# A change to a kernel

A Trainium2 kernel in raw Bass. Each change is traced through the code before it is run; then its result is given, and at the end why.

## The inputs

From the reference program:

~~~python
kernel_name = 'mk_gnn_resnorm_d2_gnn_r8_460da1'
~~~

The reference program's inputs, by name, type and shape:

~~~text
x: float32 [12500, 64]
src: int32 [400000]
dst: int32 [400000]
edge_attr_3: float32 [400000, 3]
L0_gnn_g: float32 [64, 192]
L0_gnn_mu: float32 [3, 3]
L0_gnn_sigma: float32 [3, 3]
L0_gnn_root_w: float32 [64, 64]
L0_gnn_bias: float32 [64]
L1_gnn_W_self1: float32 [64, 64]
L1_gnn_W_neigh1: float32 [64, 64]
L1_gnn_b1: float32 [64]
L1_gnn_W_self2: float32 [64, 64]
L1_gnn_W_neigh2: float32 [64, 64]
L1_gnn_b2: float32 [64]
~~~

## The kernel

This version passes the check below. Parts that the changes do not touch are left out, as marked.

~~~python
from contextlib import ExitStack
import concourse.bass as bass
from concourse import mybir
F32 = mybir.dt.float32
I32 = mybir.dt.int32
F16 = mybir.dt.float16
BF16 = mybir.dt.bfloat16
ALU = mybir.AluOpType
ACT = mybir.ActivationFunctionType
AX_X = mybir.AxisListType.X
P = 128
D = 64
K = 3
A = 3
LN_EPS = 1e-5
SIGMA_EPS = 1e-14
NT = 98
KB = 32
W = 4
JW = P // W
NU = JW // 2
RU = 4
U = 4
CB = KB // U
HB = NT // 2
HP = NT + 1
GW = NT * W
CW = HP * W
NW = NT * JW
AW = K * D + 1
TW = 3 * D
PK = 4096
DT = 2
T4 = 16
TM = 48
NI = (T4 - DT - 1) // 2
QC = DT + 1 + 6 * NI + 3
QM = QC + TM - T4
ORDER = list(range(DT + 1)) \
# ... lines 40 to 43 left out
LP = AT2 + 8
RE = 13896
ROWS = (1, 2, 1, 0)
RB = sum(ROWS)
T_WIN, T_B0, T_CHUNK, T_TILES, T_XT = 0, 11, 12, 12 + U, 12 + U + U // 2
PO = 256
T_X = T_XT + 1
TW_ = T_X + 2 * JW + 2
LW = JW // 2
BIG = float(1 << 23)
PIECES = 14
PARTS = ((0, 26), (26, 24), (50, 24), (74, 24))
def gnn_kernel(nc, x, src, dst, attr, g, mu, sigma, root_w, bias, w_self1, w_neigh1, b1,
               w_self2, w_neigh2, b2, out):
    N = x.shape[0]
    E = src.shape[0]
    NB = NT * KB
    GE = KB * P
    FULL = E // GE
    REST = E - FULL * GE
    LAST = N - (NT - 1) * P
    EVEN = FULL // 16 * 16
    PAD = NT * P - 1
    assert FULL == NT - 1 and 0 < REST < GE and REST % P == 0 and 0 < LAST < P and PAD >= N
    count = [nc.dram_tensor(f"count{k}", [3, n, P, NT, P], BF16).ap() for k, (_, n) in enumerate(PARTS)]
    idx_d = nc.dram_tensor("idx_d", [P, NB], I32).ap()
    cols_d = nc.dram_tensor("cols_d", [4, P, NB], F32).ap()
    tab_d = nc.dram_tensor("tab_d", [NT, TW_], I32).ap()
    win_d = nc.dram_tensor("win_d", [NT, JW], I32).ap()
    with ExitStack() as ctx:
        def sb(name, shape, dt=F32):
            return ctx.enter_context(nc.sbuf_tensor(name, shape, dt))
        def sem(name):
            return ctx.enter_context(nc.semaphore(name))
# ... lines 78 to 85 left out
        o = 2 * KB * D
        wgath = rE[:, o:o + 2 * CB * AW].rearrange("p (s b a) -> p s b a", s=2, a=AW)
        o += 2 * CB * AW
        onehot = rE[:, o:o + 2 * CB * P].rearrange("p (s b n) -> p s b n", s=2, n=P)
        o += 2 * CB * P
        comp = rE[:, o:o + RU * 4 * CW // 2].bitcast(F16).rearrange("p (r b c) -> p r b c", r=2 * RU, b=2)
        o_lo = o + RU * 4 * CW // 2
# ... lines 93 to 173 left out
        zero = sb("zero", [P, 2 * P], BF16)
        local = sb("local", [P, CB])
        bound = sb("bound", [P, NT])
        rcnt = tri
        bias_t = sb("bias_t", [P, 3, D])
        w0 = sb("w0", [P, 2, D])
        w1 = sb("w1", [P, D])
        w2 = sb("w2", [P, D])
        stat = sb("stat", [P, 4, NT])
        eps_t = sb("eps_t", [P, 1])
        bmx = sb("bmx", [P, KB])
        bmn = sb("bmn", [P, KB])
        sca = sb("sca", [P, 2, KB])
        scb = sb("scb", [P, 2, KB])
        top = sb("top", [P, 2])
        rowa = sb("rowa", [1, 2, P])
        rowb = sb("rowb", [1, 2, P])
        wi = sb("wi", [P, 2, KB], I32)
        wf = sb("wf", [P, 2, KB])
        cf = sb("cf", [P, 2, U])
        ci = sb("ci", [P, 2, U], I32)
        both, behind2, merged_i, parts_i, parts = sca, bmx, winw, wi, wf
        win_p = bmn
        pw = [ctx.enter_context(nc.psum_tensor(f"pw{i}", [P, 2, 512], F32)) for i in range(4)]
        pb = [pw[i // 2][:, i % 2, :] for i in range(8)]
        pu = [pw[0], pw[1], pw[3]]
        sums = pb[4:6]
        extra = pb[6]
        s_load = {k: sem(f"s_load_{k}") for k in ("src", "dst", "attr")}
        s_pad = sem("s_pad")
        s_const = sem("s_const")
        s_pre = sem("s_pre")
        s_wt = sem("s_wt")
        s_v = sem("s_v")
        s_nat = [sem(f"s_nat{f}") for f in range(5)]
        s_tr = sem("s_tr")
        s_evv = sem("s_evv")
        s_eva = sem("s_eva")
        s_sq = sem("s_sq")
        s_top = sem("s_top")
        s_hit = sem("s_hit")
        s_same = sem("s_same")
        a_mrg = sem("a_mrg")
        s_hist = sem("s_hist")
        s_pre_t = sem("s_pre_t")
        s_tile = sem("s_tile")
        s_tabw = sem("s_tabw")
        s_src = sem("s_src")
        s_out0 = sem("s_out0")
        s_outw = sem("s_outw")
        s_tabs = sem("s_tabs")
        s_bound = sem("s_bound")
        s_cfg = sem("s_cfg")
        s_root = sem("s_root")
        s_tick = [sem(f"s_tick{k}") for k in range(5)]
        a_idx = [sem(f"a_idx{s}") for s in range(2)]
        a_col = sem("a_col")
        a_g = [[sem(f"a_g{s}{u}") for u in range(U)] for s in range(2)]
        a_wg = sem("a_wg")
        a_wgd = sem("a_wgd")
        a_land = sem("a_land")
        a_loc = sem("a_loc")
        a_oh = [sem(f"a_oh{s}") for s in range(2)]
        a_comb = [sem(f"a_comb{s}") for s in range(2)]
        a_add = sem("a_add")
        a_base = sem("a_base")
        a_chunk = sem("a_chunk")
        a_list = sem("a_list")
        a_hand = sem("a_hand")
        a_ones = sem("a_ones")
        a_pair = sem("a_pair")
        a_used = sem("a_used")
        a_evac = sem("a_evac")
        a_bnd = sem("a_bnd")
        a_st = [sem(f"a_st{s}") for s in range(2)]
        f_tab = sem("f_tab")
        x_rdy = sem("x_rdy")
        x_used = sem("x_used")
        x_add = sem("x_add")
        f_dig = sem("f_dig")
        f_st = [sem(f"f_st{k}") for k in range(len(PARTS))]
        f_step = sem("f_step")
        f_done = sem("f_done")
        e_clr = sem("e_clr")
        e_x = sem("e_x")
        e_xc = sem("e_xc")
        e_res = sem("e_res")
        e_cat = sem("e_cat")
        e_tr = sem("e_tr")
        e_ca = sem("e_ca")
        e_mm = sem("e_mm")
        e_z = sem("e_z")
        e_y = sem("e_y")
        e_st = sem("e_st")
        e_sd = sem("e_sd")
        e_T = sem("e_T")
        e_nrm = sem("e_nrm")
        d_ld = [[sem(f"d_ld{s}{h}") for h in range(2)] for s in range(2)]
        d_fr = [[sem(f"d_fr{s}{h}") for h in range(2)] for s in range(2)]
        dn = [{k: sem(f"d{n}_{k}") for k in ("sum", "cat", "tr", "ca", "mm", "post", "sd", "out0", "out1", "T")}
              for n in range(2)]
        d_st = sem("d_st")
        d_var = sem("d_var")
        block = ctx.enter_context(nc.Block())
        FIELDS = 5
        nats = [src_nat, dst_nat] + [w_nat[:, k, :] for k in range(K)]
        stages = [src_st, dst_col] + [wst[:, k, :] for k in range(K)]
        QUADS = KB // 4
        def evacuate(eng, n, done):
            f, q = divmod(n, QUADS)
            eng.wait_ge(s_tr, n + 1)
            o = stages[f].rearrange("p (g k) -> p k g", k=KB)[:, 4 * q:4 * q + 4, :]
            i = pb[n % 4][:, 0:4 * NT].rearrange("p (k g) -> p k g", k=4)
            (eng.copy if eng is nc.scalar else eng.tensor_copy)(o, i).then_inc(done, 1)
        def on_act(n):
            return n < 2 * QUADS or n % 2 == 1
        def done_act(n):
            return sum(on_act(m) for m in range(n + 1))
        def done_dve(n):
            return sum(not on_act(m) for m in range(n + 1))
        FIX = {n: f for f, n in enumerate(sorted({n for _, n in PARTS}))}
        assert len(FIX) == 2
        MU_DONE, ID_DONE, H_DONE = 1, 4, 7
        NORM = ((11, 0, 28), (18, 28, 56), (25, 56, 84), (27, 84, NT))
        def loaded(eng, row, lo, hi, names):
            return nc.values_load_multi_w_load_instructions(
                row, engines=[eng], min_val=lo, max_val=hi,
                skip_runtime_bounds_check_because="the tables hold counts of the shapes")[1]
        @block.sync
        def _(sp):
            sp.wait_ge(s_pad, 1)
            for flat, nat, name in ((src, src_nat, "src"), (dst, dst_nat, "dst")):
                sp.dma_start(nat[0:EVEN, :].bitcast(I32), flat[0:EVEN * GE].rearrange("(g e) -> g e", e=GE)).then_inc(s_load[name], 16)
                for q in range(EVEN, NT):
                    n = GE if q < FULL else REST
                    sp.dma_start(nat[q:q + 1, 0:n].bitcast(I32).rearrange("o (k e) -> o k e", e=P),
                                 flat[q * GE:q * GE + n].rearrange("(o k e) -> o k e", o=1, e=P)).then_inc(s_load[name], 16)
            sp.wait_ge(s_eva, QUADS)
            sp.dma_start(idx_d, src_st).then_inc(s_src, 16)
            sp.wait_ge(s_eva, 2 * QUADS)
            sp.dma_start(cols_d[0], dst_col).then_inc(s_out0, 16)
            sp.wait_ge(s_src, 16)
            def load_idx(q):
                at = ORDER[q] * KB
                sp.dma_start(idx[:, q % 2, :], idx_d[:, at:at + KB]).then_inc(a_idx[q % 2], 16)
            def load_cols(q):
                s, at = q % 2, ORDER[q] * KB
                sp.wait_ge(a_col, q * 32 + 1)
                sp.dma_start(cols[:, s], cols_d.rearrange("f p b -> p f b")[:, :, at:at + KB]).then_inc(a_col, 16)
                sp.dma_start(tab[0:1, s * TW_:(s + 1) * TW_], tab_d[ORDER[q]:ORDER[q] + 1, :]).then_inc(a_col, 16)
            for q in range(2):
                load_idx(q)
            for k in range(K):
                sp.dma_start(w0[(k % 2) * D:(k % 2) * D + D, k // 2, :], g[:, k * D:(k + 1) * D]).then_inc(s_wt, 16)
            sp.dma_start(w0[D:2 * D, 1, :], root_w).then_inc(s_wt, 16)
            sp.dma_start(w1[0:D, :], w_self1).then_inc(s_wt, 16)
            sp.dma_start(w1[D:2 * D, :], w_neigh1).then_inc(s_wt, 16)
            sp.dma_start(w2[0:D, :], w_self2).then_inc(s_wt, 16)
            sp.dma_start(w2[D:2 * D, :], w_neigh2).then_inc(s_wt, 16)
            sp.wait_ge(s_tabw, 1)
            sp.dma_start(tab_d, tabw[0:NT, :]).then_inc(s_tabs, 16)
            sp.dma_start(win_d, winw[0:NT, :]).then_inc(s_tabs, 16)
            for k in range(K):
                sp.wait_ge(s_eva, done_act((k + 3) * QUADS - 1))
                sp.wait_ge(s_evv, done_dve((k + 3) * QUADS - 1))
                sp.dma_start(cols_d[1 + k], wst[:, k, :]).then_inc(s_outw, 16)
            sp.wait_ge(s_outw, 16 * K)
            sp.wait_ge(s_out0, 16)
            sp.wait_ge(s_tabs, 32)
            sp.sem_inc(a_col, 1)
            for q in range(2):
                load_cols(q)
            for u in range(U):
                sp.wait_ge(a_g[0][u], 16 * CB)
            load_idx(2)
            def tile_of(c, t):
                return c.rearrange("t p h n -> p t h n")[:, bass.ds(t, 1)]
            for s in range(2):
                sp.sem_inc(a_st[s], 1)
            for q in range(NT):
                part = max(k for k, (base, _) in enumerate(PARTS) if ORDER[q] >= base)
                sp.wait_ge(a_bnd, q + 1)
                if q + 2 < NT:
                    sp.wait_ge(a_list, q + 1)
                    load_cols(q + 2)
                if q + 1 < NT:
                    for u in range(U):
                        sp.wait_ge(a_g[1 - q % 2][u], 16 * CB * ((q + 1) // 2 + 1))
                if q + 3 < NT:
                    load_idx(q + 3)
                sp.wait_ge(a_evac, q * NU + (NU + 2))
                sp.dma_start(tile_of(count[part][0], ORDER[q] - PARTS[part][0]), stage[:, q % 2, None, 0:NT, :]).then_inc(a_st[q % 2], 16)
            sp.wait_ge(e_clr, 1)
            sp.dma_start(x_all[:, 0:NT - 1, :], x[0:(NT - 1) * P, :].rearrange("(t p) d -> p t d", p=P)).then_inc(e_x, 16)
            sp.dma_start(x_all[0:LAST, NT - 1, :], x[(NT - 1) * P:N, :]).then_inc(e_x, 16)
            sp.wait_ge(s_cfg, 5)
            planes = sp.value_load(cfg[0:1, 2:3], min_val=1, max_val=3)
            pieces = sp.value_load(cfg[0:1, 4:5], min_val=1, max_val=PIECES)
            tiles = {n: sp.value_load(cfg[0:1, f:f + 1], min_val=1, max_val=n) for n, f in FIX.items()}
            fixed = sp.alloc_register("fixed")
            sp.reg_mov(fixed, 1)
            sent = [sp.alloc_register(f"sent{part}") for part in range(len(PARTS))]
            for part, (base, n) in enumerate(PARTS):
                sp.reg_mov(sent[part], 1)
                with sp.Fori(0, tiles[n], 1) as c:
                    v = nc.s_assert_within(sp.snap(c - tiles[n] + n, min_val=0, max_val=n - 1), 0, n - 1,
                                           skip_runtime_bounds_check_because="the last tiles of a part")
                    sp.dma_start(ftab[0:1, :], win_d[bass.ds(v + base, 1), :]).then_inc(f_tab, 16)
                    sp.wait_ge(f_dig, sp.snap(fixed, min_val=1, max_val=NT + 1))
                    sp.sem_inc(s_tick[4], 1)
                    with sp.Fori(0, pieces, 1) as pc:
                        for k in range(2):
                            sp.dma_start(
                                tile_of(count[part][1 + k], v)[:, :, bass.ds(pc * (NT // PIECES), NT // PIECES), :],
                                stage[:, k, None, bass.ds(pc * (NT // PIECES), NT // PIECES), :]).then_inc(f_st[part], 16)
                        sp.reg_add(sent[part], sent[part], 32)
                    sp.reg_add(fixed, fixed, 1)
            for s in range(2):
                sp.wait_ge(a_st[s], 1 + 16 * (NT // 2))
            for part in range(len(PARTS)):
                sp.wait_ge(f_st[part], sp.snap(sent[part], min_val=1, max_val=1 << 24))
                sp.sem_inc(s_tick[4], 1)
            free = [sp.alloc_register(f"free{s}") for s in range(2)]
            for s in range(2):
                sp.reg_mov(free[s], 1)
            def load_counts(part, t, s):
                with sp.Fori(0, planes, 1) as pl:
                    for h in range(2):
                        sp.wait_ge(d_fr[s][h], sp.snap(free[s], min_val=1, max_val=6 * NT))
                        sp.dma_start(ring[:, s, None, None, h * HB:(h + 1) * HB, :],
                                     count[part].rearrange("l t p h n -> p l t h n")[:, bass.ds(pl, 1), bass.ds(t, 1), h * HB:(h + 1) * HB, :]
                                     ).then_inc(d_ld[s][h], 16)
                    sp.reg_add(free[s], free[s], 1)
            for _ in range(2):
                for part, (base, n) in enumerate(PARTS):
                    with sp.Fori(0, n // 2, 1) as i:
                        for s in range(2):
                            load_counts(part, i * 2 + s, s)
            for s in range(2):
                sp.wait_ge(dn[1][f"out{s}"], 16 * (NT // 2) + 16)
        @block.gpsimd
        def _(pool):
            pool.iota(iota[:], [[1, P]], base=0, channel_multiplier=0, allow_small_or_imprecise_dtypes=True).then_inc(s_const, 1)
            pool.wait_ge(s_const, 1)
            pool.iota(pidx[:], [[1, 1]], base=0, channel_multiplier=1, allow_small_or_imprecise_dtypes=True).then_inc(s_const, 1)
            pool.wait_ge(s_const, 2)
            pool.iota(iperm[:], [[1, NT], [NT, W]], base=0, channel_multiplier=0, allow_small_or_imprecise_dtypes=True).then_inc(s_const, 1)
            pool.wait_ge(s_const, 3)
            pool.iota(tile128[:], [[P, NT]], base=0, channel_multiplier=0, allow_small_or_imprecise_dtypes=True).then_inc(s_const, 1)
            pool.wait_ge(s_const, 4)
            pool.iota(tile_g[:], [[-GW * JW, NT]], base=0, channel_multiplier=0, allow_small_or_imprecise_dtypes=True).then_inc(s_const, 1)
            pool.wait_ge(s_const, 5)
            pool.iota(win_g[:], [[-GW, JW]], base=0, channel_multiplier=0, allow_small_or_imprecise_dtypes=True).then_inc(s_const, 1)
            pool.wait_ge(s_v, H_DONE)
            pool.wait_ge(s_src, 16)
            pool.sem_inc(a_wg, 2 * U)
            pool.sem_inc(a_wgd, 2 * U)
            with pool.Fori(0, NT // 2, 1) as i:
                for s in range(2):
                    pool.wait_ge(a_idx[s], 16 * (i + 1))
                    for u in range(U):
                        pool.wait_ge(a_wg, 2 * U * i + (U * s + u + 1))
                        pool.sem_inc(s_tick[1], 1)
                        pool.wait_ge(a_wgd, 2 * U * i + (U * s + u + 1))
                        pool.sem_inc(s_tick[1], 1)
                        for b in range(CB):
                            pool.indirect_dma_start(
                                out=gath[:, s, u * CB + b, :], out_offset=None, in_=x,
                                in_offset=bass.IndirectOffsetOnAxis(ap=idx[:, s, u * CB + b:u * CB + b + 1], axis=0),
                            ).then_inc(a_g[s][u], 16)
                        if u == U - 1:
                            pool.wait_ge(a_g[s][u], 16 * CB * (i + 1))
                            pool.sem_inc(s_tick[1], 1)
        @block.scalar
        def _(act):
            act.dma_start(musig[:, 0, :], mu.rearrange("k a -> (k a)").partition_broadcast(P)).then_inc(s_pre, 16)
            act.dma_start(musig[:, 1, :], sigma.rearrange("k a -> (k a)").partition_broadcast(P)).then_inc(s_pre, 16)
            act.wait_ge(s_pad, 2)
            act.dma_start(attr_nat[0:EVEN], attr[0:EVEN * GE, :].rearrange("(g e) a -> g e a", e=GE)).then_inc(s_load["attr"], 16)
            for q in range(EVEN, NT):
                n = GE if q < FULL else REST
                act.dma_start(attr_nat[q:q + 1, 0:n, :].rearrange("o (k e) a -> o k (e a)", e=P),
                              attr[q * GE:q * GE + n, :].rearrange("(o k e) a -> o k (e a)", o=1, e=P)).then_inc(s_load["attr"], 16)
            for j, b in enumerate((bias, b1, b2)):
                act.dma_start(bias_t[:, j, :], b.partition_broadcast(P)).then_inc(s_wt, 16)
            for n in range(2 * QUADS):
                evacuate(act, n, s_eva)
            act.wait_ge(s_load["attr"], 16 * (NT - EVEN + 1))
            act.wait_ge(s_v, MU_DONE)
            for j in range(K * A):
                if j:
                    act.wait_ge(s_sq, 2 * j)
                act.activation(sq_nat, attr_nat[:, :, j % A], ACT.Square,
                               bias=consts[0:NT, 0, j:j + 1]).then_inc(s_sq, 1)
            act.wait_ge(s_sq, 2 * K * A)
            for k in range(K):
                act.activation(w_nat[:, k, :], w_nat[:, k, :], ACT.Exp).then_inc(s_nat[2 + k], 1)
            for n in range(2 * QUADS, FIELDS * QUADS):
                if on_act(n):
                    evacuate(act, n, s_eva)
            act.sem_inc(a_evac, 2)
            act.sem_inc(a_chunk, 2)
            def rows(s, u, v):
                for b in range(sum(ROWS[:v]), sum(ROWS[:v + 1])):
                    bb = u * CB + b
                    for k in range(K):
                        ins = act.activation(wgath[:, u % 2, b, k * D:(k + 1) * D], gath[:, s, bb, :], ACT.Copy,
                                             scale=cols[:, s, 1 + k, bb:bb + 1])
                    if b == RB - 1:
                        ins.then_inc(a_wg, 1)
            places = [act.alloc_register(f"place{k}") for k in range(T_B0)]
            def copied(m, s, part=None):
                if not part:
                    act.wait_ge(a_mrg, m * 8 + 2)
                    act.sem_inc(s_tick[2], 1)
                    act.load(places, tab[0:1, s * TW_:s * TW_ + T_B0])
                for j in range(JW) if part is None else range(8 * part, 8 * part + 8):
                    v = act.snap(places[T_WIN + j // 3], min_val=0, max_val=(1 << 24) - 1)
                    at = nc.s_assert_within(act.snap(v // PO ** (j % 3) % PO, min_val=0, max_val=AT2), 0, AT2,
                                            skip_runtime_bounds_check_because="the tables hold places of two columns")
                    ins = act.copy(both[:, :, j], gm[:, bass.ds(at, 2)])
                if part is None or part == 3:
                    ins.then_inc(a_mrg, 1)
            def windows(i, s, last=False, merged=None, m=None):
                act.wait_ge(a_st[s], 16 * i + 1)
                act.sem_inc(s_tick[2], 1)
                for u in range(U):
                    ahead = u < U - 1 or not last
                    s2, u2 = (s, u + 1) if u < U - 1 else (1 - s, 0)
                    i2 = i if (u < U - 1 or s == 0) else i + 1
                    if ahead:
                        act.wait_ge(a_chunk, 2 * U * i + (U * s + u + 2))
                        act.sem_inc(s_tick[2], 1)
                        if u2 == 0:
                            act.wait_ge(a_col, 64 * i2 + (32 * s2 + 33))
                            act.sem_inc(s_tick[2], 1)
                        act.wait_ge(a_g[s2][u2], 16 * CB * (i2 + 1))
                        act.sem_inc(a_land, 1)
                    for jj in range(4):
                        j = 4 * u + jj
                        act.wait_ge(a_used, 2 * NU * i + (s * NU + j + RU + 1))
                        act.copy(stage[:, s, :, j * 2 * W:(j + 1) * 2 * W].rearrange("p h (w n) -> p w h n", w=2),
                                 pu[j % 3][:, :, 0:CW].rearrange("p w (h n) -> p w h n", n=W)).then_inc(a_evac, 1)
                        if ahead:
                            rows(s2, u2, jj)
                        if merged == "run" and j == NU - 4:
                            copied(m, 1 - s)
                        if merged == "parts" and 7 <= j < 11:
                            copied(m, 1 - s, j - 7)
            act.wait_ge(a_ones, 1)
            act.wait_ge(a_col, 33)
            act.wait_ge(a_g[0][0], 16 * CB)
            act.sem_inc(a_land, 1)
            for v in range(4):
                rows(0, 0, v)
            windows(0, 0)
            windows(0, 1)
            windows(1, 0, False, "parts", 0)
            with act.Fori(0, NI, 1) as i:
                windows(i * 3 + 1, 1)
                windows(i * 3 + 2, 0, False, "parts", i * 4 + 1)
                windows(i * 3 + 2, 1, False, "parts", i * 4 + 2)
                windows(i * 3 + 3, 0)
                windows(i * 3 + 3, 1, False, "parts", i * 4 + 3)
                windows(i * 3 + 4, 0, False, "parts", i * 4 + 4)
            windows(QC // 2 - 2, 1)
            windows(QC // 2 - 1, 0, False, "parts", 4 * NI + 1)
            windows(QC // 2 - 1, 1)
            with act.Fori(0, (QM - QC) // 2 - 1, 1) as i:
                for s in range(2):
                    windows(i + QC // 2, s)
            windows(QM // 2 - 1, 0)
            windows(QM // 2 - 1, 1, False, "run", QM - TM)
            with act.Fori(0, (NT - QM) // 2 - 1, 1) as i:
                for s in range(2):
                    windows(i + QM // 2, s, False, "parts", i * 2 + (QM - TM + 1 + s))
            windows(NT // 2 - 1, 0, False, "parts", NT - 1 - TM)
            windows(NT // 2 - 1, 1, True)
            def deviation_of(b, lo, hi):
                act.wait_ge(e_st, b + 1)
                act.activation(stat[:, 2, lo:hi], stat[:, 1, lo:hi], ACT.Sqrt, bias=eps_t[:], scale=1.0 / D).then_inc(e_sd, 1)
            def rows_of(c):
                s, n = c % 2, min(4, NT - 4 * c)
                act.copy(cat0[:, s, 0:n, K * D:2 * P], x_all[:, 4 * c:4 * c + n, :]).then_inc(e_xc, 1)
            act.wait_ge(e_x, 32)
            act.wait_ge(f_done, 1)
            rows_of(0)
            rows_of(1)
            for c in range(25):
                s, n = c % 2, min(4, NT - 4 * c)
                act.wait_ge(e_tr, c + 1)
                if c >= 2:
                    act.wait_ge(e_mm, c - 1)
                for h in range(2):
                    ins = act.copy(catT0[:, s, h, 0:n, :], pb[2 * s + h][:, 0:n * P].rearrange("p (t q) -> p t q", q=P))
                ins.then_inc(e_ca, 1)
                if c + 2 < 25:
                    rows_of(c + 2)
                for b, (at, lo, hi) in enumerate(NORM):
                    if c == at:
                        deviation_of(b, lo, hi)
                act.wait_ge(e_z, c + 1)
                if c >= 2:
                    act.wait_ge(e_res, c - 1)
                act.activation(y0[:, s, 0:n, :], z0[:, s, 0:n, :], ACT.Silu).then_inc(e_y, 1)
            for b, (at, lo, hi) in enumerate(NORM):
                if at >= 25:
                    deviation_of(b, lo, hi)
            for n in range(2):
# ... lines 583 to 586 left out
                def transposed(t, s):
                    act.wait_ge(m["tr"], t + 3)
                    act.wait_ge(m["mm"], t + 1)
                    act.copy(catT[:, s, :], pb[2 + s][:, 0:P]).then_inc(m["ca"], 1)
                def deviation(t, s, last=False):
                    act.wait_ge(d_var, t + 1)
                    act.activation(sd, bag[:, 1:2], ACT.Sqrt, bias=eps_t[:], scale=1.0).then_inc(m["sd"], 1)
                    act.wait_ge(m["post"], t + 3)
                    if last:
                        act.dma_start(out[(NT - 1) * P:N, :], ot[0:LAST, s, :]).then_inc(m[f"out{s}"], 16)
                    else:
                        act.dma_start(out[bass.ds(t * P, P), :], ot[:, s, :]).then_inc(m[f"out{s}"], 16)
                transposed(0, 0)
# ... lines 600 to 610 left out
        def _(pe):
            pe.wait_ge(s_v, ID_DONE)
            waits = {0: s_nat[0], 1: s_nat[1], 2: s_nat[2], 3: s_nat[3], 4: s_nat[4]}
            def field(f):
                pe.wait_ge(waits[f], 1)
                for q in range(QUADS):
                    n = f * QUADS + q
                    if n >= 4:
                        pe.wait_ge(s_eva, done_act(n - 4))
                        if done_dve(n - 4):
                            pe.wait_ge(s_evv, done_dve(n - 4))
                    for j in range(4):
                        t = pe.transpose(pb[n % 4][:, j * NT:(j + 1) * NT],
                                         nats[f][:, (4 * q + j) * P:(4 * q + j + 1) * P], ident[0:NT, 0:NT])
                    t.then_inc(s_tr, 1)
# ... lines 626 to 665 left out
            def part_of(word, c, size, top):
                v = pe.snap(word, min_val=0, max_val=(1 << 24) - 1)
                return pe.snap(v // size if c else v % size, min_val=1, max_val=top)
            def pairs(bank, many, slot, before):
                ins = pe.matmul(bank[:, 0:1], zero[:, 0:P], zero[:, 0:1], start=True, stop=False, skip_group_check=True)
# ... lines 671 to 682 left out
            def rest(many):
                pe.wait_ge(x_add, pe.snap(xk, min_val=1, max_val=1 << 24))
                pairs(extra, many, lambda q: q % RU + RU, None)
                pe.reg_add(xk, xk, 1)
            def chunk(t, s, u):
                if u == 0:
                    pe.wait_ge(a_col, 32 * t + 33)
                    pe.sem_inc(s_tick[0], 1)
                    pe.load(words, tab[0:1, bass.ds(s * TW_ + T_TILES, T_X + 1 - T_TILES)])
                many = part_of(words[u // 2], u % 2, P, NT)
                pe.wait_ge(a_wg, U * t + (2 * U + u + 1))
                pe.sem_inc(s_tick[0], 1)
                pe.wait_ge(a_wgd, U * t + (2 * U + u + 1))
                pe.sem_inc(s_tick[0], 1)
                side = u % 2
                with pe.Fori(0, many, 1):
                    k = pe.snap(oh[side], min_val=1, max_val=1 << 24)
                    pe.wait_ge(a_oh[side], k + 1)
                    for bb in range(CB):
                        ins = pe.matmul(sums[side][:, 0:AW], onehot[:, side, bb, :], wgath[:, side, bb, :],
                                        start=(bb == 0), stop=(bb == CB - 1))
                    ins.then_inc(a_comb[side], 1)
                    pe.reg_add(oh[side], oh[side], 1)
            def evacuated(t, n):
                if n == 0:
                    pe.wait_ge(a_evac, t * NU + 2)
                elif n >= 3:
                    pe.wait_ge(a_evac, t * NU + n)
# ... lines 711 to 727 left out
            def next_of(t):
                return pe.snap((t + 1) % 2, min_val=0, max_val=1)
            def first_tile(t):
                s = pe.snap(t % 2, min_val=0, max_val=1)
                pe.wait_ge(a_col, 32 * t + 33)
                pe.sem_inc(s_tick[0], 1)
                for u in range(U):
                    if u % 2 == 0:
                        pe.load(many_w, tab[0:1, bass.ds(s * TW_ + (T_X + u // 2 * LW), LW)])
                    for n in range(u * NU // U, (u + 1) * NU // U):
                        evacuated(t, n)
                        pe.sem_inc(s_tick[0], 1)
                        for w in range(2):
                            pairs(pu[n % 3][:, w, :], part_of(many_w[(2 * n + w) % LW], 1, PK, NB // 2), lambda q: q % (2 * RU),
                                  a_chunk if n % (NU // U) == 2 and w == 0 else None)
                        pe.matmul(pu[n % 3][:, 1, 0:1], zero[:, 0:P], zero[:, 0:1], start=False, stop=False,
                                  skip_group_check=True).then_inc(a_used, 1)
# ... lines 745 to 747 left out
            def listed(s):
                with pe.Fori(0, pe.snap(xn, min_val=1, max_val=JW), 1) as e:
                    v = pe.snap(xw, min_val=JW, max_val=(1 << 24) - 1)
                    rest(pe.snap(v // JW, min_val=1, max_val=NB // 2))
                    pe.load([xw], tab[0:1, bass.ds(s * TW_ + e * 2 + (T_X + 2), 1)])
                pe.sem_inc(a_list, 1)
            def tile_counts(t, pairs_w, late=True, s=None):
                other = next_of(t) if s is None else 1 - s
                s = pe.snap(t % 2, min_val=0, max_val=1) if s is None else s
                for u in range(U):
                    for n in range(u * NU // U, (u + 1) * NU // U):
                        if late and n == 2:
                            pe.wait_ge(x_add, pe.snap(xk, min_val=1, max_val=1 << 24))
                            pe.sem_inc(s_tick[0], 1)
                        unit(t, n, pairs_w)
                        if late and n == 2 // max(1, pairs_w) - 1:
# ... lines 764 to 791 left out
            for part, (base, n) in enumerate(PARTS):
                with pe.Fori(0, tiles[n], 1):
                    pe.wait_ge(f_tab, pe.snap(fixed, min_val=16, max_val=16 * NT + 16))
                    pe.sem_inc(s_tick[0], 1)
                    with pe.Fori(0, wins, 1) as c:
                        w = nc.s_assert_within(pe.snap(c - wins + JW, min_val=0, max_val=JW - 1), 0, JW - 1,
# ... lines 798 to 805 left out
            def turned(c):
                s, n = c % 2, min(4, NT - 4 * c)
                pe.wait_ge(e_cat, c + 1)
                pe.wait_ge(e_xc, c + 1)
                if c >= 2:
                    pe.wait_ge(e_ca, c - 1)
                for h in range(2):
                    for t in range(n):
                        ins = pe.transpose(pb[2 * s + h][:, t * P:(t + 1) * P], cat0[:, s, t, h * P:(h + 1) * P], ident[:])
                ins.then_inc(e_tr, 1)
            def weighted(c):
                s, n = c % 2, min(4, NT - 4 * c)
                pe.wait_ge(e_ca, c + 1)
                if c >= 2:
                    pe.wait_ge(e_z, c - 1)
                for t in range(n):
                    for h in range(2):
                        ins = pe.matmul(pb[6 + s][:, t * D:(t + 1) * D], catT0[:, s, h, t, :], w0[:, h, :],
                                        start=(h == 0), stop=(h == 1))
                ins.then_inc(e_mm, 1)
# ... lines 826 to 855 left out
                def turn(t, s):
                    pe.wait_ge(m["cat"], t + 1)
                    pe.wait_ge(m["ca"], t + 1)
                    pe.transpose(pb[2 + s][:, 0:P], cat[:, s, :], ident[:]).then_inc(m["tr"], 1)
                def apply(t, s):
                    pe.wait_ge(m["ca"], t + 3)
                    pe.wait_ge(m["post"], t + 1)
                    pe.matmul(pb[4 + s][:, 0:D], catT[:, s, :], weights[:], start=True, stop=True).then_inc(m["mm"], 1)
# ... lines 864 to 875 left out
        def _(dve):
            chain = [0]
            def link(ins):
                chain[0] += 1
                ins.then_inc(s_v, 1)
                dve.wait_ge(s_v, chain[0])
            V = nc.vector
# ... lines 883 to 931 left out
            def scan(a, b, size, rows):
                step = 1
                while step < size:
                    V.tensor_tensor(b[rows, 0, step:size], a[rows, 0, step:size], a[rows, 0, 0:size - step], ALU.max)
                    V.tensor_copy(b[rows, 0, 0:step], a[rows, 0, 0:step])
                    V.tensor_tensor(b[rows, 1, 0:size - step], a[rows, 1, 0:size - step], a[rows, 1, step:size], ALU.max)
                    link(V.tensor_copy(b[rows, 1, size - step:size], a[rows, 1, size - step:size]))
                    a, b = b, a
                    step *= 2
                return a
# ... lines 942 to 971 left out
            def gauss(j):
                k, a = divmod(j, A)
                dve.wait_ge(s_sq, 2 * j + 1)
                if a == 0:
                    V.tensor_scalar(w_nat[:, k, :], sq_nat, consts[0:NT, 3, j:j + 1], None, ALU.mult).then_inc(s_sq, 1)
                else:
                    V.scalar_tensor_tensor(w_nat[:, k, :], sq_nat, consts[0:NT, 3, j:j + 1], w_nat[:, k, :],
                                           ALU.mult, ALU.add).then_inc(s_sq, 1)
# ... lines 980 to 990 left out
            def running(a, b):
                step = 1
                while step < JW:
                    V.tensor_tensor(b[:, :, step:JW], a[:, :, step:JW], a[:, :, 0:JW - step], ALU.add)
                    link(V.tensor_copy(b[:, :, 0:step], a[:, :, 0:step]))
                    a, b = b, a
                    step *= 2
                return a
# ... lines 999 to 1091 left out
            def add_sums(k, side):
                done = dve.snap(cs[side], min_val=1, max_val=1 << 24)
                a = acc[:, bass.ds(dve.snap(prev[side], min_val=0, max_val=NT - 1), 1), :].rearrange("p t a -> p (t a)")
                dve.wait_ge(a_comb[side], done)
                dve.wait_ge(a_add, k)
                V.tensor_tensor(a, sums[side][:, 0:AW], a, ALU.add).then_inc(a_add, 1)
            def ones_of(r, b, base):
                one = isinstance(r, int)
                V.tensor_tensor(lo1h[:, r] if one else lo1h[:, bass.ds(r, 1)].rearrange("p o c b -> p (o c) b"), iota_2[:],
                                locol[:, bass.ds(b, 2)][:, None, :].broadcast_to([P, P, 2]), ALU.is_equal)
                for h in range(2):
                    out_c = comp[:, r, h, 0:GW] if one else comp[:, bass.ds(r, 1), h, 0:GW].rearrange("p o c -> p (o c)")
                    if isinstance(base, float):
                        ins = V.tensor_scalar(out_c, iperm[:], base, gcol[:, bass.ds(b + h, 1)], ALU.add, ALU.is_equal)
                    else:
                        ins = V.tensor_scalar(out_c, iperm[:], gcol[:, bass.ds(b + h, 1)], base, ALU.subtract, ALU.is_equal)
                return ins
            def ones_at(r, j, at, even):
                V.tensor_tensor(lo1h[:, r], iota_2[:], lr[:, None, bass.ds(even, 2)].broadcast_to([P, P, 2]), ALU.is_equal)
                for h in range(2):
                    ins = V.tensor_scalar(comp[:, r, h, 0:GW], iperm[:], float(GW * j), gr[:, bass.ds(at + h, 1)],
                                          ALU.add, ALU.is_equal)
                return ins
            def pairs_of(b0, many, base, free, slot):
                with dve.Fori(0, many, 1) as c:
                    q = dve.snap(xr, min_val=1, max_val=1 << 24)
                    r = slot(q)
                    dve.wait_ge(x_used, q + free)
                    b = nc.s_assert_within(b0 + c * 2, 0, NB, skip_runtime_bounds_check_because="b0 + 2 many <= NB + 1")
                    ones_of(r, b, base).then_inc(x_rdy, 1)
                    dve.reg_add(xr, xr, 1)
            def rest_of(b0, many, base):
                pairs_of(b0, many, base, RU, lambda q: q % RU + RU)
            def rest_used():
                dve.wait_ge(x_used, dve.snap(xr, min_val=1, max_val=1 << 24) + (2 * RU - 1))
            words = [dve.alloc_register(f"word{k}") for k in range(T_X + 2)]
            def part_of(word, c, size, low, top):
                v = dve.snap(word, min_val=0, max_val=(1 << 24) - 1)
                return dve.snap(v // size if c else v % size, min_val=low, max_val=top)
            def slot_of(t):
                return dve.snap(t % 2, min_val=0, max_val=1) if not isinstance(t, int) else t % 2
            def words_of(t, s):
                dve.wait_ge(a_col, t * 32 + 33)
                dve.sem_inc(s_tick[3], 1)
                dve.load(words, tab[0:1, bass.ds(s * TW_, T_X + 2)])
            def prepare(t, s, u):
                dve.wait_ge(a_land, U * t + (u + 1))
                dve.sem_inc(s_tick[3], 1)
                dve.wait_ge(a_chunk, U * t + (u + 1))
                dve.sem_inc(s_tick[3], 1)
                n, side = CB - RB, u % 2
                here = cols[:, bass.ds(s, 1), :, u * CB:(u + 1) * CB].rearrange("p o f b -> p (o f) b")
                V.tensor_tensor(wgath[:, side, RB:CB, 0:K * D].rearrange("p b (k d) -> p b k d", d=D),
                                gath[:, bass.ds(s, 1), u * CB + RB:(u + 1) * CB, :].rearrange("p o b d -> p (o b) d")[:, :, None, :]
                                .broadcast_to([P, n, K, D]),
                                here[:, 1:1 + K, RB:CB].rearrange("p k b -> p b k")[:, :, :, None].broadcast_to([P, n, K, D]),
                                ALU.mult).then_inc(a_wgd, 1)
                first = part_of(words[T_CHUNK + u], 0, P, 0, NT - 1)
                many = part_of(words[T_CHUNK + u], 1, P, 1, NT)
                with dve.Fori(0, many, 1) as c:
# ... lines 1152 to 1159 left out
                    dve.wait_ge(a_loc, k)
                    V.tensor_tensor(onehot[:, side], iota[:, None, :].broadcast_to([P, CB, P]),
                                    local[:, :, None].broadcast_to([P, CB, P]),
                                    ALU.is_equal).then_inc(a_oh[side], 1)
                    dve.reg_mov(prev[side], tile)
                    dve.reg_add(cs[side], cs[side], 1)
                    dve.reg_add(ck, ck, 1)
            def tile_base(t):
                return tile_g[:, t:t + 1] if isinstance(t, int) else tile_g[:, bass.ds(t, 1)]
            def at_hand(q, t, pairs_w):
                dve.wait_ge(a_pair, q * NU)
                n = (AT1, AT2)[pairs_w - 1]
                b0 = nc.s_assert_within(dve.snap(words[T_B0], min_val=0, max_val=NB - n), 0, NB - n,
                                        skip_runtime_bounds_check_because="the tables hold batches up to NB - n")
                for k in range(2):
                    V.tensor_copy(lr[:, k * LP:k * LP + n], locol[:, bass.ds(b0 + k, n)])
                V.tensor_scalar(gr[:, 0:n], gcol[:, bass.ds(b0, n)], tile_base(t), None, ALU.add).then_inc(a_hand, 1)
                dve.wait_ge(a_hand, q + (1 - DT))
            def merge_step(m, k):
                dve.wait_ge(a_mrg, m * 8 + k)
            def merge_ahead(q, t, m, s):
                dve.wait_ge(a_col, q * 32 + 33)
                dve.sem_inc(s_tick[3], 1)
                dve.load(many_w[0:1], tab[0:1, bass.ds(s * TW_ + T_B0, 1)])
                b0 = nc.s_assert_within(dve.snap(many_w[0], min_val=0, max_val=NB - AT1), 0, NB - AT1,
                                        skip_runtime_bounds_check_because="the tables hold batches up to NB - AT1")
                V.tensor_scalar(gm[:, 0:AT1], gcol[:, bass.ds(b0, AT1)], tile_base(t), float(P), ALU.add, ALU.mult).then_inc(a_mrg, 1)
                merge_step(m, 1)
                V.tensor_tensor(gm[:, 0:AT1], gm[:, 0:AT1], locol[:, bass.ds(b0, AT1)], ALU.add).then_inc(a_mrg, 1)
# ... lines 1189 to 1201 left out
            def merged_counts(q, t, s=None, behind=2, following=None):
                other = slot_of(q + 1) if s is None else 1 - s
                s = slot_of(q) if s is None else s
                dve.wait_ge(a_pair, q * NU)
                V.tensor_copy(parts[:], parts_i[:]).then_inc(a_hand, 1)
                words_of(q, s)
                dve.wait_ge(a_hand, q + (1 - DT))
                for u in range(U):
                    for n in range(u * NU // U, (u + 1) * NU // U):
                        free = n + 1 if behind < 2 else max(n + 1, min(n + 3, 4))
                        dve.wait_ge(a_used, q * NU + free)
                        r = 2 * n % (2 * RU)
# ... lines 1214 to 1228 left out
            def merge_between(n, q, following, other):
                t, m = following
                if n == 6:
                    merge_ahead(q + 1, t, m, other)
                if n == NU - 2:
                    merge(m)
            def base_of(q, t):
                V.tensor_scalar(wbase[:], win_g[:], tile_base(t), None, ALU.add).then_inc(a_base, 1)
                dve.wait_ge(a_base, q + 1)
                dve.sem_inc(s_tick[3], 1)
            def bound_of(t, s):
                V.tensor_reduce(bound[:, t:t + 1] if isinstance(t, int) else bound[:, bass.ds(t, 1)],
                                stage[:, bass.ds(s, 1), NT, :].rearrange("p o n -> p (o n)"), AX_X, ALU.max).then_inc(a_bnd, 1)
            def first_tile(t):
# ... lines 1243 to 1245 left out
                for u in range(U):
                    if u % 2 == 0:
                        dve.load(many_w, tab[0:1, bass.ds(s * TW_ + (T_X + u // 2 * LW), LW)])
                    for n in range(u * NU // U, (u + 1) * NU // U):
                        for w in range(2):
                            word = many_w[(2 * n + w) % LW]
                            pairs_of(part_of(word, 0, PK, 0, NB - 2), part_of(word, 1, PK, 1, NB // 2),
                                     float(GW * (2 * n + w)) if t == 0 else wbase[:, 2 * n + w:2 * n + w + 1], 0, lambda q: q % (2 * RU))
                        if n % (NU // U) == 1:
                            prepare(t, s, u)
                dve.wait_ge(a_evac, t * NU + (NU + 2))
                dve.sem_inc(s_tick[3], 1)
                bound_of(t, s)
            def listed(t, s):
                with dve.Fori(0, dve.snap(xn, min_val=1, max_val=JW), 1) as e:
# ... lines 1261 to 1263 left out
                    dve.wait_ge(a_used, t * NU + (NU + RU))
                    dve.sem_inc(s_tick[3], 1)
                    rest_of(b0, many, wbase[:, bass.ds(j, 1)])
                    dve.load(xw, tab[0:1, bass.ds(s * TW_ + e * 2 + (T_X + 2), 2)])
# ... lines 1268 to 1274 left out
            def tile_counts(q, t, pairs_w, late=True, s=None, following=None):
                other = slot_of(q + 1) if s is None else 1 - s
                s = slot_of(q) if s is None else s
                words_of(q, s)
                at_hand(q, t, pairs_w)
# ... lines 1280 to 1309 left out
            def by_merge(m):
                return m + TM, m
# ... lines 1312 to 1355 left out
            for part, (base, n) in enumerate(PARTS):
                dve.sem_inc(f_st[part], 1)
                dve.reg_mov(sent, 1)
                with dve.Fori(0, tiles[n], 1) as c:
                    v = nc.s_assert_within(dve.snap(c - tiles[n] + (base + n), min_val=base, max_val=base + n - 1), base, base + n - 1,
                                           skip_runtime_bounds_check_because="the last tiles of a part")
                    dve.wait_ge(f_st[part], dve.snap(sent, min_val=1, max_val=1 << 24))
                    dve.sem_inc(s_tick[3], 1)
                    dve.wait_ge(f_tab, dve.snap(fixed, min_val=16, max_val=16 * NT + 16))
                    dve.sem_inc(s_tick[3], 1)
                    with dve.Fori(0, wins, 1) as cw:
                        w = nc.s_assert_within(dve.snap(cw - wins + JW, min_val=0, max_val=JW - 1), 0, JW - 1,
# ... lines 1368 to 1372 left out
                        dve.wait_ge(f_step, q)
                        dve.sem_inc(s_tick[3], 1)
                        rest_of(dve.snap(word % PK, min_val=0, max_val=NB - 2), dve.snap(word // PK, min_val=1, max_val=NB // 2), fbase[:])
                        rest_used()
# ... lines 1377 to 1387 left out
                        dve.wait_ge(x_add, dve.snap(xk, min_val=1, max_val=1 << 24))
                        dve.sem_inc(s_tick[3], 1)
                    dve.sem_inc(f_dig, 1)
                    dve.reg_add(fixed, fixed, 16)
                    with dve.Fori(0, pieces, 1):
                        dve.reg_add(sent, sent, 32)
                dve.wait_ge(f_st[part], dve.snap(sent, min_val=1, max_val=1 << 24))
                dve.sem_inc(s_tick[3], 1)
            dve.sem_inc(f_done, 1)
            link(V.tensor_scalar(rcnt[:], acc[:, :, K * D], 1.0, None, ALU.max))
# ... lines 1398 to 1400 left out
            GR = [(c, c % 2, min(4, NT - 4 * c)) for c in range(25)]
            def scale(c, s, n):
                if c >= 2:
                    dve.wait_ge(e_tr, c - 1)
                V.tensor_tensor(cat0[:, s, 0:n, 0:K * D], acc[:, 4 * c:4 * c + n, 0:K * D],
                                rcnt[:, 4 * c:4 * c + n, None].broadcast_to([P, n, K * D]), ALU.mult).then_inc(e_cat, 1)
            def biased(c, s, n):
                dve.wait_ge(e_mm, c + 1)
                V.tensor_tensor(z0[:, s, 0:n, :], pb[6 + s][:, 0:n * D].rearrange("p (t d) -> p t d", d=D),
                                bias_t[:, 0:1, :].broadcast_to([P, n, D]), ALU.add).then_inc(e_z, 1)
            def residual(c, s, n):
                dve.wait_ge(e_y, c + 1)
                V.tensor_tensor(acc[:, 4 * c:4 * c + n, 0:D], y0[:, s, 0:n, :], x_all[:, 4 * c:4 * c + n, :], ALU.add).then_inc(e_res, 1)
            def normed_part(b, part):
# ... lines 1415 to 1417 left out
                def wide(k):
                    return stat[:, k, lo:hi, None].broadcast_to([P, hi - lo, D])
# ... lines 1420 to 1435 left out
                elif part == 5:
                    link(V.tensor_tensor(h1, h0, T1[:, lo:hi, 0, :], ALU.subtract))
                else:
                    link(V.tensor_copy(T1[:, lo:hi, 1, :], h1))
                    link(V.tensor_tensor(T1[:, lo:hi, 2, :], h1, T1[:, lo:hi, 1, :], ALU.subtract))
# ... lines 1441 to 1443 left out
            PARTS_N = 7
# ... lines 1445 to 1459 left out
            for n in range(2):
# ... lines 1461 to 1464 left out
                def average(t, s):
                    dve.reg_add(seen[s], seen[s], planes)
                    dve.wait_ge(d_fr[s][1], dve.snap(seen[s], min_val=1, max_val=1 << 24))
                    dve.wait_ge(m["tr"], t + 1)
                    V.tensor_reduce(tot[:, s, :], pb[s][:, 0:TW].rearrange("p (c d) -> p d c", c=3), AX_X, ALU.add).then_inc(m["sum"], 1)
                    dve.wait_ge(m["sum"], t + 3)
                    V.tensor_scalar(cat[:, s, D:2 * D], tot[:, s, :], rcnt[:, bass.ds(t, 1)] if not isinstance(t, int) else rcnt[:, t:t + 1],
                                    None, ALU.mult)
                    V.tensor_reduce(cat[:, s, 0:D], tile_of(table, t), AX_X, ALU.add).then_inc(m["cat"], 1)
                def tile_of(tb, t):
                    one = tb[:, t:t + 1] if isinstance(t, int) else tb[:, bass.ds(t, 1)]
                    return one.rearrange("p o c d -> p (o d) c")
                def piece_of(tb, t, c):
                    one = tb[:, t:t + 1, c, :] if isinstance(t, int) else tb[:, bass.ds(t, 1), c, :]
                    return one.rearrange("p o d -> p (o d)")
                def hidden(t, s, i):
                    dve.wait_ge(m["mm"], t + 3)
                    V.tensor_tensor(zt, pb[4 + s][:, 0:D], bias_t[:, 1, :], ALU.add).then_inc(d_st, 1)
                    dve.wait_ge(d_st, t * 4 + 1)
                    V.tensor_scalar(piece_of(T2, t, 0), zt, 0.0, None, ALU.max).then_inc(d_st, 1)
                    dve.wait_ge(d_st, t * 4 + 2)
                    dve.wait_ge(m["post"], t + 2)
                    V.scalar_tensor_tensor(rt, zt, 0.0, piece_of(T2, t, 0), ALU.max, ALU.subtract).then_inc(d_st, 1)
                    dve.wait_ge(d_st, t * 4 + 3)
                    V.tensor_copy(piece_of(T2, t, 1), rt).then_inc(d_st, 1)
                    dve.wait_ge(d_st, t * 4 + 4)
                    V.tensor_tensor(piece_of(T2, t, 2), rt, piece_of(T2, t, 1), ALU.subtract).then_inc(m["post"], 1)
                def normed(t, s, i):
# ... lines 1493 to 1501 left out
                    dve.wait_ge(d_st, t * 4 + (base + 3))
                    dve.sem_inc(s_tick[3], 1)
                    V.bn_aggr(bag, bst).then_inc(d_var, 1)
                    dve.wait_ge(m["sd"], t + 1)
# ... lines 1506 to 1521 left out
_INS = ["x", "src", "dst", "edge_attr_3", "L0_gnn_g", "L0_gnn_mu", "L0_gnn_sigma", "L0_gnn_root_w", "L0_gnn_bias",
        "L1_gnn_W_self1", "L1_gnn_W_neigh1", "L1_gnn_b1", "L1_gnn_W_self2", "L1_gnn_W_neigh2", "L1_gnn_b2"]
def kernel(**inputs):
# ... lines 1525 to 1529 left out
    for name in _INS:
        a = np.ascontiguousarray(inputs[name])
        arrays[f"in_{name}"] = a
        args.append(nc.dram_tensor(f"in_{name}", a.shape, mybir.dt.from_np(a.dtype), kind="ExternalInput").ap())
    shape = arrays["in_x"].shape
    args.append(nc.dram_tensor("out", shape, F32, kind="ExternalOutput").ap())
# ... lines 1536 to 1539 left out
~~~

## The check

Each version is built for the chip and then run in the instruction-level simulator with its race detector on. The run must end, and the outputs must be finite and agree with the reference within bounds. A version can fail by a data race, a semaphore race, a deadlock, NaN or inf, wrong values, a read of memory that it has not written, or a refusal by the build. The simulator fills memory that was never written with NaN and refuses most reads of bytes that still belong to an earlier tile.

## Change 1, to the kernel above

~~~diff
--- before.py
+++ after.py
@@ -441,9 +441,8 @@
                                 out=gath[:, s, u * CB + b, :], out_offset=None, in_=x,
                                 in_offset=bass.IndirectOffsetOnAxis(ap=idx[:, s, u * CB + b:u * CB + b + 1], axis=0),
                             ).then_inc(a_g[s][u], 16)
-                        if u == U - 1:
-                            pool.wait_ge(a_g[s][u], 16 * CB * (i + 1))
-                            pool.sem_inc(s_tick[1], 1)
+                        pool.wait_ge(a_g[s][u], 16 * CB * i + 16 * (CB - 1))
+                        pool.sem_inc(s_tick[1], 1)
         @block.scalar
         def _(act):
             act.dma_start(musig[:, 0, :], mu.rearrange("k a -> (k a)").partition_broadcast(P)).then_inc(s_pre, 16)
~~~

### Trace

1. The single hunk is in the `pool` block, the gather loop. Removed: `if u == U - 1:` with `pool.wait_ge(a_g[s][u], 16 * CB * (i + 1))` and its `sem_inc(s_tick[1], 1)`. Added: after every chunk u, `pool.wait_ge(a_g[s][u], 16 * CB * i + 16 * (CB - 1))` and `sem_inc(s_tick[1], 1)`. It touches semaphores `a_g[s][u]` and `s_tick[1]`. The DMAs, `gath`, `idx` and shapes are unchanged.

2. Numbers. `CB = KB // U = 8`, `U = 4`, `NT // 2 = 49` trips. Each chunk issues 8 indirect DMAs, each `.then_inc(a_g[s][u], 16)`, so one trip adds 128. New thresholds: i=0 gives 112, i=1 gives 240, i=24 gives 3184, i=48 gives 6256. Full totals at those trips are 128, 256, 3200, 6272. The wait always stands one DMA short of the total.

3. Can the new wait hang? The eight DMAs before it on the Pool queue need nothing that comes after it. They raise the semaphore to 128(i+1), above the threshold. `a_wg` and `a_wgd` are waited before the gathers as before, and the next chunk only starts later. No cycle is closed by a wait satisfied by DMAs already issued.

4. Is the removed full wait needed for data? Readers of `gath` are ACT and DVE. ACT does `act.wait_ge(a_g[s2][u2], 16 * CB * (i2 + 1))` before `rows`, then `act.sem_inc(a_land, 1)`, and DVE's `prepare` waits `a_land`. Both see the whole chunk through the full count, so Pool's early passage gives no reader stale rows.

5. Is `idx` overwritten early? SP loads `idx` slot q%2 again only after `sp.wait_ge(a_g[1 - q % 2][u], 16 * CB * ((q + 1) // 2 + 1))` for all four u, followed by `load_idx(q + 3)`. Those are full counts. For q=0 this waits 128 on the four `a_g[1]` and then does `load_idx(3)`, into slot 1. This closes the question.

6. Can increments of trip i+1 on `a_g[s][u]` mix with those of trip i? The gather of trip i+1 waits `a_wg` at `2 * U * (i + 1) + (U * s + u + 1)`; with the initial 8 that needs ACT's increment for chunk (i, s, u), which follows ACT's full wait on `a_g[s][u]`. The trips are separated. Confusion can only arise inside one trip.

7. Inside one trip: is the state "a_g[s][u] >= 112" made by a determined set of increments? Eight DMAs are issued back to back with no wait between them, all on one semaphore. The Trainium skill's DMA page states that a DMA runs on up to 16 engines that finish independently, each posting +1, and that two DMAs in flight sharing one semaphore let a later one's early completions fill the count of an earlier one. It also says that nothing orders DMAs across the engines. So 112 can come from DMAs 0 to 6 complete, from DMAs 1 to 7 complete, or from 14 engines' share of all eight. Different increments can meet this wait. Issue order on the Pool queue does not select which.

8. Is that form already used elsewhere in the printed code? `a_col` takes two DMAs and is waited at 32q+33, the total, and `load_cols` waits `a_col` at 32q+1 before issuing. `e_x` is waited at 32, the total of two. `f_tab` has one DMA outstanding, closed by `f_dig`. The printed `a_g` waits of SP and ACT are totals, as Pool's was. No printed line waits for part of a batch, so nothing here closes step 7. The same fault recurs at every u, s and i, first at i=0, s=0, u=0 with threshold 112.

9. Does the harmlessness for data clear it? Pool's wait guards nothing read after it, so values stay right. A semaphore race is nevertheless a failure in its own right, and this wait is met by an undetermined seven eighths of the increments.

10. Weighing: hang, stale data and early overwrite close by steps 3 to 6. The ambiguous wait of step 7 exists from the first chunk on every schedule, since all eight DMAs are issued before it. The forecast is a semaphore race on `a_g[0][0]`; the doubt is only whether transfers of one queue are taken as ordered, which the skill denies.

Verdict before the run: it fails with a semaphore race (chance of passing: 12 in 100).

### Result

The version failed with a semaphore race.

~~~text
SemaphoreRace: Pool (I-2189) waits for semaphore $140 a_g00 >= 112, which can be met by Pool (I-2162) (incremented it to 16), Pool (I-2165) (incremented it to 32), Pool (I-2168) (incremented it to 48), Pool (I-2171) (incremented it to 64), Pool (I-2174) (incremented it to 80), Pool (I-2177) (incremented it to 96), Pool (I-2180) (incremented it to 112) and also by Pool (I-2165) (incremented it to 32), Pool (I-2168) (incremented it to 48), Pool (I-2171) (incremented it to 64), Pool (I-2174) (incremented it to 80), Pool (I-2177) (incremented it to 96), Pool (I-2180) (incremented it to 112), Pool (I-2183) (incremented it to 128): on hardware the wait may pass after either.
~~~

## Trying a fix

Step 7 found this: `a_g00 >= 112` is met by Pool I-2162 to I-2180 or by I-2165 to I-2183, because all eight gathers precede the wait. Standing before the eighth gather, the same threshold leaves only the first seven to count, while each chunk keeps its wait.

~~~diff
--- before.py
+++ after.py
@@ -438,10 +438,11 @@
                         pool.sem_inc(s_tick[1], 1)
                         for b in range(CB):
+                            if b == CB - 1:
+                                pool.wait_ge(a_g[s][u], 16 * CB * i + 16 * (CB - 1))
+                                pool.sem_inc(s_tick[1], 1)
                             pool.indirect_dma_start(
                                 out=gath[:, s, u * CB + b, :], out_offset=None, in_=x,
                                 in_offset=bass.IndirectOffsetOnAxis(ap=idx[:, s, u * CB + b:u * CB + b + 1], axis=0),
                             ).then_inc(a_g[s][u], 16)
-                        pool.wait_ge(a_g[s][u], 16 * CB * i + 16 * (CB - 1))
-                        pool.sem_inc(s_tick[1], 1)
         @block.scalar
         def _(act):
~~~

At trip i, 128i + 112 is now exactly what has been issued on `a_g[s][u]`, and the eighth increment is ordered after the wait. Earlier trips are complete through ACT's full wait and `a_wg`. The seven gathers need nothing later, so no cycle forms. Readers and the `idx` reload keep their full counts. The remaining doubt is the absent full Pool wait at u = 3, but the passing kernel already had none at u = 0 to 2. Chance of passing: 88 in 100.

The patched version passed the check.

The run confirms that seven issued gathers make the threshold a total; no chip ran it. The patch cures the fault and keeps one gather outstanding per chunk. It gives up the eighth gather's overlap with the seven before it, though no data needs that order. Waiting for `16 * CB * (i + 1)` after the loop would also name one set, but would leave no gather of the chunk outstanding.

## Why change 1 failed

The deciding rule is in the message: a wait must not be one that different increments can meet. The Trainium skill's DMA page gives the reason: engines finish independently, and DMAs in flight on one semaphore can fill each other's count. Before the change, Pool's wait at u = 3 asked for the full total, and u = 0 to 2 had none. No printed reader relies on Pool's early pass.

The trace in hindsight. The forecast of the failure was right, and step 7 decided it.

Step 5 is false in "SP loads `idx` slot q%2 again only after" the wait on `a_g[1 - q % 2][u]`. `load_idx(q + 3)` fills slot 1 - q%2, as the step's own example (q=0, `load_idx(3)`, slot 1) shows. `load_idx(2)` fills slot 0 after the separate `sp.wait_ge(a_g[0][u], 16 * CB)`. The conclusion stands, since both waits are full totals.

The totals and thresholds of step 2 hold. The result settles step 10's doubt: the checker does not take these transfers of one queue as completing in order. The patched version passed without Pool's full wait at u = 3, which agrees with step 6: ACT's full wait and `a_wg` separate the trips.

To carry over. When a change adds or lowers a wait so that it asks for less than the total of several DMAs in flight on one semaphore, check whether another subset of them reaches the same count. The increments that such a wait does not count have to be ordered after the wait or after the increments that it counts; otherwise the wait has to ask for the total, or the part waited for needs its own semaphore, with every other waiter adjusted to both totals.
